# A change to a kernel

A Trainium2 kernel in Tile for eight cores. Each change is traced through the code before it is run; then its result is given, and at the end why.

## The inputs

From the reference program:

~~~python
kernel_name = 'mk_adj_resnorm_d2_adj_512_10e2f9'
_drawn_inputs = setup_float32
def setup_float32(seed: int = 0):
    np.random.seed(seed)
    _w = jnp.asarray
    def _rec_inputs():
        import jax
        import jax.numpy as jnp
        _gk = jax.random.key(0)
        x = -0.0005207 + 1.001 * jax.random.normal(jax.random.fold_in(_gk, 1), (16, 1024, 512), jnp.float32)
        _w = (1.0 + jnp.arange(1024, dtype=jnp.float32)) ** -0.5
        _w = _w / _w.mean()
        _pij = jnp.clip(0.015625 * _w[:, None] * _w[None, :], 0.0, 1.0)
        _a = jax.random.uniform(jax.random.fold_in(_gk, 2), (16, 1024, 1024)) < _pij
        _a = jnp.logical_or(_a, jnp.eye(1024, dtype=bool))
        _af = _a.astype(jnp.float32)
        adj = _af
        return x, adj
    x, adj = _rec_inputs()
    def _L0_gnn_setup():
        import jax, jax.numpy as jnp
        import numpy as np
        N = 4096
        F_IN = 512
        UNITS = 64
        HEADS = 8
        NEG_BIG = -10000000000.0
        key = jax.random.key(0)
        ks = jax.random.split(key, 7)
        X = jax.random.normal(ks[0], (1, N, F_IN), dtype=jnp.float32)
        A = (jax.random.uniform(ks[1], (1, N, N)) < 0.008).astype(jnp.float32)
        A = jnp.maximum(A, jnp.eye(N, dtype=jnp.float32)[None])
        glorot = lambda k, shp: jax.random.uniform(k, shp, jnp.float32, -1.0, 1.0) * jnp.sqrt(6.0 / (shp[-2] + shp[-1]))
        W = glorot(ks[2], (HEADS, F_IN, UNITS))
        b = jnp.zeros((HEADS, UNITS), dtype=jnp.float32)
        a_self = glorot(ks[3], (HEADS, UNITS, 1))[..., 0]
        a_neigh = glorot(ks[4], (HEADS, UNITS, 1))[..., 0]
        return {'X': X, 'A': A, 'W': W, 'b': b, 'a_self': a_self, 'a_neigh': a_neigh}
    _L0_gnn_all = _L0_gnn_setup()
    _L0_gnn_in = {k: v for k, v in _L0_gnn_all.items() if k in ('W', 'b', 'a_self', 'a_neigh', )}
    del _L0_gnn_all
    def _L1_gnn_setup():
        import jax, jax.numpy as jnp
        import numpy as np
        EPS = 1e-06
        key = jax.random.key(0)
        k1, k2, k3 = jax.random.split(key, 3)
        B, N, F, O = (8, 4096, 512, 512)
        x = jax.random.normal(k1, (B, N, F), dtype=jnp.float32)
        adj = jax.random.uniform(k2, (B, N, N), dtype=jnp.float32)
        W = jax.random.normal(k3, (O, 2 * F), dtype=jnp.float32) * (1.0 / np.sqrt(2 * F))
        return {'x': x, 'adj': adj, 'W': W}
    _L1_gnn_all = _L1_gnn_setup()
    _L1_gnn_in = {k: v for k, v in _L1_gnn_all.items() if k in ('W', )}
    del _L1_gnn_all
    return {
        "x": x,
        "adj": adj,
        "L0_gnn_W": _L0_gnn_in["W"],
        "L0_gnn_b": _L0_gnn_in["b"],
        "L0_gnn_a_self": _L0_gnn_in["a_self"],
        "L0_gnn_a_neigh": _L0_gnn_in["a_neigh"],
        "L1_gnn_W": _L1_gnn_in["W"],
    }
def setup_float32(seed=0):
    import zlib
    import numpy as np
    out = dict(_drawn_inputs(seed))
    spreads = {'L0_gnn_b': (0.0, 0.1)}
    factors = {}
    for name, (base, spread) in spreads.items():
        noise = np.random.default_rng([zlib.crc32(name.encode()), seed]).standard_normal(out[name].shape)
        drawn = base * np.exp(spread * noise) if base else spread * noise
        out[name] = jnp.asarray(drawn.astype(out[name].dtype))
    for name, factor in factors.items():
        out[name] = (out[name] * factor).astype(out[name].dtype)
    return out
def setup_inputs():
    return {k: jnp.asarray(v).astype(jnp.bfloat16) for k, v in setup_float32(0).items()}
~~~

## The kernel

This version passes the check below. Lines that stand in the diff are not repeated here, as marked.

~~~python
from concourse import mybir, bass
from concourse.libnrt import PhysicalAddress, get_dma_mask_from_physical, logical_to_physical_core_id
from concourse.masks import make_identity
bf16 = mybir.dt.bfloat16
f32 = mybir.dt.float32
ALU = mybir.AluOpType
AF = mybir.ActivationFunctionType
ENG = mybir.EngineType
# ... lines 9 to 15 stand in the diff
    n, m = len(main), len(side)
    k = 0
    for i, c in enumerate(main):
        c()
        due = m if end <= start else int(m * min(1.0, max(0.0, ((i + 1) / n - start) / (end - start))) + 1e-9)
        while k < due:
            side[k]()
            k += 1
    while k < m:
        side[k]()
        k += 1
def input_shard_spec():
    c = ("core_a", "core_b", "hbm")
    return {"x": (c, None, None), "adj": (c, None, None)}
def order_after(tc, later, earlier):
    tc.add_manual_dep(later.ins, earlier.ins.name,
                      mybir.DependencyInfo(mybir.DependencyClass.NoSync, mybir.DependencyReason.DATA),
                      reason="first matmul of the bank clears it")
def kernel(tc, ins, outs):
    nc = tc.nc
    x_d, adj_d, out = ins["x"], ins["adj"], outs[0]
    W0_d, b_d, as_d, an_d, W1_d = (ins["L0_gnn_W"], ins["L0_gnn_b"], ins["L0_gnn_a_self"], ins["L0_gnn_a_neigh"],
                                   ins["L1_gnn_W"])
# ... lines 39 to 45 stand in the diff
        tc.sbuf_pool(name="work", bufs=2) as wp,
        tc.sbuf_pool(name="small", bufs=4) as sp,
        tc.psum_pool(name="pg", bufs=4) as pg,
        tc.psum_pool(name="po", bufs=4) as po,
    ):
        ident = cp.tile([128, 128], bf16, name="ident")
        make_identity(nc, ident[:])
        ones = cp.tile([128, 128], bf16, name="ones")
        G.memset(ones[:], 1.0)
        eps_t = cp.tile([128, 1], f32, name="eps")
        G.memset(eps_t[:], 1e-5)
        brow = cp.tile([1, H * U], bf16, name="brow")
        a_s = cp.tile([128, 4], bf16, name="a_s")
        a_n = cp.tile([128, 4], bf16, name="a_n")
        ablk = cp.tile([128, 72], bf16, name="ablk")
        W0 = cp.tile([128, KT, H, U], bf16, name="W0")
        x_t = [bp.tile([128, NT, F], bf16, name="x%d" % g) for g in range(NG)]
        def load_x(g, eng):
            for q in range(2):
                eng.dma_start(out=x_t[g][:, 4 * q:4 * q + 4, :],
                              in_=x_d[g, 512 * q:512 * q + 512, :].rearrange("(t p) f -> p t f", p=128))
        a_nat = {}
        def load_a(g, eng):
            for ib in range(NT):
                a_nat[g, ib] = wp.tile([128, N], bf16, name="anat", bufs=10)
                eng.dma_start(out=a_nat[g, ib][:], in_=adj_d[g, ib * 128:ib * 128 + 128, :])
        nc.scalar.dma_start(out=a_s[:], in_=as_d[:, :].rearrange("(a b) u -> (b u) a", b=2))
        nc.scalar.dma_start(out=a_n[:], in_=an_d[:, :].rearrange("(a b) u -> (b u) a", b=2))
        for kt in range(KT):
            nc.scalar.dma_start(out=W0[:, kt, :, :],
# ... lines 76 to 87 stand in the diff
            G.tensor_copy(out=ablk[64 * b:64 * b + 64, 8 + b:8 + b + 55:18], in_=a_n[64 * b:64 * b + 64, :])
        W0T = wp.tile([128, 4, F], bf16, name="TD", bufs=4)
        for hp in range(4):
            ps = pg.tile([128, F], bf16, name="g")
            for kt in range(KT):
# ... lines 93 to 98 stand in the diff
            for hp in range(4):
                mm = T_.matmul(ps[:, kt, :], lhsT=W0T[:, hp, kt * 128:kt * 128 + 128],
                               rhs=ablk[:, 16 * hp:16 * hp + 16], start=first is None, stop=kt == 3 and hp == 3)
                if first is not None:
# ... lines 103 to 167 stand in the diff
                    T_.matmul(ps[:], lhsT=xT[g][:, kt, jt * 128:jt * 128 + 128], rhs=W0[:, kt, :, :], start=False,
# ... lines 169 to 195 stand in the diff
                st[b] = mm
            def part(q):
                if q == 0 and kind == "P":
                    st["dg"] = wp.tile([128, NT, 128], bf16, name="diag")
                    for ib in range(NT):
# ... lines 201 to 207 stand in the diff
                    if kind == "P":
                        for hf in range(2):
                            M = pg.tile([128, 512], f32, name="g")
                            for ib in range(4):
                                T_.matmul(M[:, ib * 128:ib * 128 + 128],
                                          lhsT=a_nat[g, 4 * hf + ib][:, jt * 128:jt * 128 + 128],
                                          rhs=st["dg"][:, 4 * hf + ib, :], start=ib == 0, stop=ib == 3)
                            S.activation(out=Tt[:, e, 512 * hf:512 * hf + 512], in_=M[:], func=AF.Relu,
                                         bias=nw_[g][:, jt, h:h + 1])
                    elif kind == "M":
                        S.activation(out=Tt[:, e, :], in_=R_[g, h][:], func=AF.Relu, bias=nw_[g][:, jt, h:h + 1])
                    else:
                        V.tensor_scalar(out=Tt[:, e, :], in0=R_[g, h][:], scalar1=w_[g][:, jt, h:h + 1],
                                        scalar2=None, op0=ALU.max)
                if kind != "P":
                    V.tensor_tensor(out=Tt[:], in0=Tt[:], in1=AT[g][:, 2 * q:2 * q + 2, :], op=ALU.mult)
                for e in range(2):
                    jt = 2 * q + e
# ... lines 226 to 352 stand in the diff
            c()
        send(tc, nc, out, recv, ot)
def send(tc, nc, out, recv, ot):
    npc = NG * NT
    tiles = [ot[g][t] for g in range(NG) for t in range(NT)]
    with tc.collective(replica_groups=[list(range(8))], shared_outs=[recv[:, :, :, :]], sems=npc // 2) as cc:
        for arm in tc.SwitchCoreId([ENG.Pool, ENG.SP], n=256):
            r = arm.logical % 8
            base = arm.logical - r
            me = int(arm) % 128
            dst = logical_to_physical_core_id(base, arm.node_id_4, trn_type="TRN2")
            if r:
                pa = PhysicalAddress.from_phys(dst, node_id=arm.node_id_4)
                mask = get_dma_mask_from_physical(me, dst)
                for i in range(npc):
                    cc.remote_dma(recv[r - 1, i], tiles[i][:, :], remote_sem=cc.sems[i // 2], pid=pa.pnc,
                                  routing_id=pa.rid, dma_engine_mask=mask)
            else:
                cc.wait_entry_barrier(synchronizes=[recv[:, :, :, :]])
                n = 0
                for k in range(1, 8):
                    src = logical_to_physical_core_id(base + k, arm.node_id_4, trn_type="TRN2")
                    n += bin(get_dma_mask_from_physical(src, dst)).count("1")
                for i in range(0, npc, 2):
                    for t in (i, i + 1):
                        nc.sync.dma_start(out=out[t // 8, (t % 8) * 128:(t % 8) * 128 + 128, :], in_=tiles[t][:, :])
                    cc.wait_inc(cc.sems[i // 2], 2 * n, acquire=[recv[:, i:i + 2]])
                    for t in (i, i + 1):
                        nc.sync.dma_start(out=out[2 + t // 8:16:2, (t % 8) * 128:(t % 8) * 128 + 128, :],
                                          in_=recv[:, t])
~~~

## The check

Each version is built for the chip and then run in the instruction-level simulator with its race detector on. The run must end, and the outputs must be finite and agree with the reference within bounds. A version can fail by a data race, a semaphore race, a deadlock, NaN or inf, wrong values, a read of memory that it has not written, or a refusal by the build. The simulator fills memory that was never written with NaN and refuses most reads of bytes that still belong to an earlier tile. Tile gives a tile its slot at its first write; tiles of one tag take their slots in the order in which the code first writes them, while other ready work may be reordered; a deadlock over slots is found when the kernel is built.

## Change 1, to the kernel above

~~~diff
--- before.py
+++ after.py
@@ -9,7 +9,8 @@
 N, F, H, U = 1024, 512, 8, 64
 NT, KT = N // 128, F // 128
 NG = 2
-TYPES = {0: "DDDDPPPP", 1: "DDDDMMMM"}
+TYPES = {0: "DPDPDPDP", 1: "DMDMDMDM"}
+BOUND = 50.0
 def heads_of(g, kinds):
     return [h for h in range(H) if TYPES[g][h] in kinds]
 def merge(main, side, start=0.0, end=1.0):
@@ -39,7 +40,7 @@
     V, S, G, T_ = nc.vector, nc.scalar, nc.gpsimd, nc.tensor
     recv = nc.dram_tensor("recv", [7, NG * NT, 128, F], bf16)
     r_dram = nc.dram_tensor("r_rows", [NG, H, N], bf16)
-    deg_dram = nc.dram_tensor("deg_rows", [NG, 1, N], bf16)
+    n_dram = nc.dram_tensor("n_rows", [NG, H, N], f32)
     with (
         tc.sbuf_pool(name="const", bufs=1) as cp,
         tc.sbuf_pool(name="big", bufs=1) as bp,
@@ -76,12 +77,12 @@
                                 in_=W0_d[:, kt * 128:kt * 128 + 128, :].rearrange("h p u -> p h u"))
         nc.scalar.dma_start(out=brow[:], in_=b_d[:, :].rearrange("(o h) u -> o (h u)", o=1))
         load_x(0, nc.sync)
+        load_x(1, nc.sync)
         load_a(0, nc.sync)
-        W1n = [wp.tile([128, 2, 2 * F], bf16, name="TP", bufs=4) for _ in range(2)]
+        W1n = [wp.tile([128, 2, 2 * F], bf16, name="TD", bufs=4) for _ in range(2)]
         for q in range(2):
             nc.sync.dma_start(out=W1n[q][:],
                               in_=W1_d[256 * q:256 * q + 256, :].rearrange("(t p) f -> p t f", p=128))
-        load_x(1, nc.sync)
         G.memset(ablk[:], 0.0)
         for b in range(2):
             G.tensor_copy(out=ablk[64 * b:64 * b + 64, b:b + 55:18], in_=a_s[64 * b:64 * b + 64, :])
@@ -93,6 +94,7 @@
                 T_.transpose(ps[:, kt * 128:kt * 128 + 128], W0[:, kt, 2 * hp:2 * hp + 2, :], ident[:])
             V.tensor_copy(out=W0T[:, hp, :], in_=ps[:])
         Wa = cp.tile([128, KT, 16], bf16, name="Wa")
+        Wl = cp.tile([128, KT, 16], bf16, name="Wl")
         ps = pg.tile([128, KT, 16], f32, name="g")
         first = None
         for kt in range(KT):
@@ -103,65 +105,137 @@
                     order_after(tc, mm, first)
                 first = mm
         V.tensor_copy(out=Wa[:], in_=ps[:])
+        V.tensor_tensor(out=Wl[:], in0=ps[:], in1=Wa[:], op=ALU.subtract)
         xT, w_, nw_, v1_, v_, r_, AT, fv, fb, R_ = {}, {}, {}, {}, {}, {}, {}, {}, {}, {}
-        def prep_chunks(g):
+        top = cp.tile([128, NG], f32, name="top")
+        def prep(g):
             xT[g] = bp.tile([128, KT, N], bf16, name="xT", bufs=2)
-            def tr(q):
+            for q in range(4):
                 ps = pg.tile([128, KT, 256], bf16, name="g")
                 for it in range(2):
                     for kt in range(KT):
                         T_.transpose(ps[:, kt, it * 128:it * 128 + 128],
                                      x_t[g][:, 2 * q + it, kt * 128:kt * 128 + 128], ident[:])
                 (S.copy if q % 2 else V.tensor_copy)(out=xT[g][:, :, 256 * q:256 * q + 256], in_=ps[:])
-            def scal():
-                ps = pg.tile([128, NT, 16], f32, name="g")
-                prev = None
-                for it in range(NT):
-                    for kt in range(KT):
-                        mm = T_.matmul(ps[:, it, :], lhsT=xT[g][:, kt, it * 128:it * 128 + 128], rhs=Wa[:, kt, :],
-                                       start=prev is None, stop=it == NT - 1 and kt == KT - 1)
+            ps = pg.tile([128, NT, 16], f32, name="g")
+            prev = None
+            for it in range(NT):
+                for kt in range(KT):
+                    mm = T_.matmul(ps[:, it, :], lhsT=xT[g][:, kt, it * 128:it * 128 + 128], rhs=Wa[:, kt, :],
+                                   start=prev is None, stop=it == NT - 1 and kt == KT - 1)
+                    if prev is not None:
+                        order_after(tc, mm, prev)
+                    prev = mm
+            V.tensor_reduce(out=top[:, g:g + 1], in_=ps[:], axis=mybir.AxisListType.XY, op=ALU.max,
+                            apply_absolute_value=True)
+            sc = cp.tile([128, NT, 16], f32, name="sc%d" % g)
+            V.tensor_scalar(out=sc[:], in0=ps[:], scalar1=BOUND, scalar2=-BOUND, op0=ALU.min, op1=ALU.max)
+            r_[g] = cp.tile([128, NT, H], bf16, name="r%d" % g)
+            w_[g] = cp.tile([128, NT, H], f32, name="w%d" % g)
+            v1_[g] = cp.tile([128, NT, H], f32, name="v1%d" % g)
+            v_[g] = cp.tile([128, NT, H], f32, name="v%d" % g)
+            nw_[g] = cp.tile([128, NT, H], f32, name="nw%d" % g)
+            S.activation(out=r_[g][:], in_=sc[:, :, 0:8], func=AF.Exp, scale=-0.8)
+            S.activation(out=w_[g][:], in_=sc[:, :, 8:16], func=AF.Exp, scale=0.8)
+            S.activation(out=v1_[g][:], in_=sc[:, :, 8:16], func=AF.Exp, scale=0.2)
+            V.tensor_tensor(out=v_[g][:], in0=w_[g][:], in1=v1_[g][:], op=ALU.mult)
+            V.tensor_scalar(out=nw_[g][:], in0=w_[g][:], scalar1=-1.0, scalar2=None, op0=ALU.mult)
+            rr = wp.tile([H, N], bf16, name="rr", bufs=1)
+            ps = pg.tile([H, N], bf16, name="g")
+            for it in range(NT):
+                T_.transpose(ps[:, it * 128:it * 128 + 128], r_[g][:, it, :], ident[:])
+            S.copy(out=rr[:], in_=ps[:])
+            nc.gpsimd.dma_start(out=r_dram[g], in_=rr[:])
+        def load_r(g):
+            for h in range(H):
+                if TYPES[g][h] != "P":
+                    R_[g, h] = wp.tile([128, N], bf16, name="R", bufs=6)
+                    nc.gpsimd.dma_start(out=R_[g, h][:], in_=r_dram[g, h:h + 1, :].broadcast_to([128, N]))
+        def exact_attention(g):
+            sn = cp.tile([128, NT, 16], f32, name="sn")
+            ps = pg.tile([128, NT, 16], f32, name="g")
+            prev = None
+            for it in range(NT):
+                for kt in range(KT):
+                    for Wp in (Wa, Wl):
+                        mm = T_.matmul(ps[:, it, :], lhsT=xT[g][:, kt, it * 128:it * 128 + 128], rhs=Wp[:, kt, :],
+                                       start=prev is None, stop=it == NT - 1 and kt == KT - 1 and Wp is Wl)
                         if prev is not None:
                             order_after(tc, mm, prev)
                         prev = mm
-                r_[g] = cp.tile([128, NT, H], bf16, name="r%d" % g)
-                w_[g] = cp.tile([128, NT, H], f32, name="w%d" % g)
-                v1_[g] = cp.tile([128, NT, H], f32, name="v1%d" % g)
-                v_[g] = cp.tile([128, NT, H], f32, name="v%d" % g)
-                nw_[g] = cp.tile([128, NT, H], f32, name="nw%d" % g)
-                S.activation(out=r_[g][:], in_=ps[:, :, 0:8], func=AF.Exp, scale=-0.8)
-                S.activation(out=w_[g][:], in_=ps[:, :, 8:16], func=AF.Exp, scale=0.8)
-                S.activation(out=v1_[g][:], in_=ps[:, :, 8:16], func=AF.Exp, scale=0.2)
-                V.tensor_tensor(out=v_[g][:], in0=w_[g][:], in1=v1_[g][:], op=ALU.mult)
-                V.tensor_scalar(out=nw_[g][:], in0=w_[g][:], scalar1=-1.0, scalar2=None, op0=ALU.mult)
-                rr = wp.tile([H, N], bf16, name="rr", bufs=1)
-                ps = pg.tile([H, N], bf16, name="g")
-                for it in range(NT):
-                    T_.transpose(ps[:, it * 128:it * 128 + 128], r_[g][:, it, :], ident[:])
-                S.copy(out=rr[:], in_=ps[:])
-                nc.gpsimd.dma_start(out=r_dram[g], in_=rr[:])
-                for h in order_of(g):
-                    if TYPES[g][h] != "P":
-                        R_[g, h] = wp.tile([128, N], bf16, name="R", bufs=6)
-                        nc.gpsimd.dma_start(out=R_[g, h][:], in_=r_dram[g, h:h + 1, :].broadcast_to([128, N]))
-            return [lambda q=q: tr(q) for q in range(4)] + [scal]
+            V.tensor_copy(out=sn[:], in_=ps[:])
+            for h in range(H):
+                nc.sync.dma_start(out=n_dram[g, h].rearrange("(t p) -> p t", p=128), in_=sn[:, :, 8 + h])
+            for h in range(H):
+                fh = sp.tile([128, NT, U], bf16, name="hb")
+                for jt in range(NT):
+                    ps = pg.tile([128, U], f32, name="g")
+                    T_.matmul(ps[:], lhsT=ones[0:1, :], rhs=brow[:, h * U:h * U + U], start=True, stop=False)
+                    for kt in range(KT):
+                        T_.matmul(ps[:], lhsT=xT[g][:, kt, jt * 128:jt * 128 + 128], rhs=W0[:, kt, h, :], start=False,
+                                  stop=kt == KT - 1)
+                    V.tensor_copy(out=fh[:, jt, :], in_=ps[:])
+                nb = wp.tile([128, N], f32, name="TP", bufs=4)
+                nc.sync.dma_start(out=nb[:], in_=n_dram[g, h:h + 1, :].broadcast_to([128, N]))
+                with tc.For_i(0, NT, 1) as it:
+                    am = wp.tile([128, N], bf16, name="TP", bufs=4)
+                    nc.sync.dma_start(out=am[:], in_=adj_d[g, bass.ds(it * 128, 128), :])
+                    e = wp.tile([128, N], f32, name="TD", bufs=4)
+                    mk = wp.tile([128, N], f32, name="TD", bufs=4)
+                    p = wp.tile([128, N], bf16, name="TP", bufs=4)
+                    pT = wp.tile([128, NT, 128], bf16, name="TP", bufs=4)
+                    one = sp.tile([128, 4], f32, name="one")
+                    V.tensor_copy(out=one[:, 0:1].unsqueeze(2), in_=sn[:, bass.ds(it, 1), h:h + 1])
+                    S.activation(out=e[:], in_=nb[:], func=AF.Identity, bias=one[:, 0:1])
+                    V.scalar_tensor_tensor(out=e[:], in0=e[:], scalar=0.2, in1=e[:], op0=ALU.mult, op1=ALU.max)
+                    V.tensor_scalar(out=mk[:], in0=am[:], scalar1=1e10, scalar2=-1e10, op0=ALU.mult, op1=ALU.add)
+                    V.tensor_tensor(out=e[:], in0=e[:], in1=mk[:], op=ALU.add)
+                    V.tensor_reduce(out=one[:, 1:2], in_=e[:], axis=mybir.AxisListType.X, op=ALU.max, negate=True)
+                    S.activation(out=p[:], in_=e[:], func=AF.Exp, bias=one[:, 1:2], accum_out=one[:, 2:3])
+                    V.reciprocal(out=one[:, 3:4], in_=one[:, 2:3])
+                    ps = pg.tile([128, NT, 128], bf16, name="g")
+                    for jt in range(NT):
+                        T_.transpose(ps[:, jt, :], p[:, jt * 128:jt * 128 + 128], ident[:])
+                    V.tensor_copy(out=pT[:], in_=ps[:])
+                    ps = pg.tile([128, U], f32, name="g")
+                    for jt in range(NT):
+                        T_.matmul(ps[:], lhsT=pT[:, jt, :], rhs=fh[:, jt, :], start=jt == 0, stop=jt == NT - 1)
+                    hb = sp.tile([128, 1, U], bf16, name="hx")
+                    V.tensor_scalar(out=hb[:, 0, :], in0=ps[:], scalar1=one[:, 3:4], scalar2=0.0, op0=ALU.mult,
+                                    op1=ALU.max)
+                    xs = x_t[g][:, bass.ds(it, 1), h * U:h * U + U]
+                    V.tensor_tensor(out=xs, in0=xs, in1=hb[:], op=ALU.add)
+        def guard():
+            bad = cp.tile([128, NG], bf16, name="bad")
+            V.tensor_scalar(out=bad[:], in0=top[:], scalar1=BOUND, scalar2=None, op0=ALU.is_gt)
+            ps = pg.tile([1, NG], f32, name="g")
+            T_.matmul(ps[:], lhsT=ones[:, 0:1], rhs=bad[:], start=True, stop=True)
+            cnt = cp.tile([1, 1], mybir.dt.int32, name="cnt")
+            tot = cp.tile([1, 1], f32, name="tot")
+            V.tensor_reduce(out=tot[:], in_=ps[:], axis=mybir.AxisListType.X, op=ALU.add)
+            V.tensor_copy(out=cnt[:], in_=tot[:])
+            val = nc.values_load(cnt[0:1, 0:1], min_val=0, max_val=128 * NG)
+            with tc.If(val > 0):
+                for g in range(NG):
+                    exact_attention(g)
+                for g in range(NG):
+                    V.memset(xT[g][:], 0.0)
+                V.memset(brow[:], 0.0)
         def at_chunks(g):
             AT[g] = bp.tile([128, NT, N], bf16, name="AT%d" % g)
             def tr(ib):
                 ps = pg.tile([128, NT, 128], bf16, name="g")
                 for jt in range(NT):
                     T_.transpose(ps[:, jt, :], a_nat[g, ib][:, jt * 128:jt * 128 + 128], ident[:])
-                (S.copy if ib % 2 else V.tensor_copy)(out=AT[g][:, :, ib * 128:ib * 128 + 128], in_=ps[:])
+                (V.tensor_copy if g == 0 and ib % 2 else S.copy)(out=AT[g][:, :, ib * 128:ib * 128 + 128], in_=ps[:])
             return [lambda ib=ib: tr(ib) for ib in range(NT)]
         def feat_chunks(g):
-            hb = heads_of(g, "PM")
-            nb = len(hb)
-            h0 = hb[0] if nb else 0
             fv[g] = bp.tile([128, NT, H, U + 1], bf16, name="fv", bufs=2)
-            fb[g] = bp.tile([128, NT, 4, U + 1], bf16, name="fb", bufs=2)
+            fb[g] = bp.tile([128, NT, 4, U + 2], bf16, name="fb", bufs=2)
+            G.memset(fb[g][:, :, :, U + 1:U + 2], 1.0)
             def one(jt):
                 V.tensor_copy(out=fv[g][:, jt, :, U:U + 1], in_=v1_[g][:, jt, :].unsqueeze(2))
-                if nb:
-                    V.tensor_copy(out=fb[g][:, jt, 0:nb, U:U + 1], in_=v_[g][:, jt, h0:h0 + nb].unsqueeze(2))
+                V.tensor_copy(out=fb[g][:, jt, :, U:U + 1], in_=v_[g][:, jt, 1:8:2].unsqueeze(2))
                 ps = pg.tile([128, H, U], f32, name="g")
                 T_.matmul(ps[:], lhsT=ones[0:1, :], rhs=brow[:], start=True, stop=False)
                 for kt in range(KT):
@@ -169,27 +243,18 @@
                               stop=kt == KT - 1)
                 V.tensor_tensor(out=fv[g][:, jt, :, 0:U], in0=ps[:],
                                 in1=v1_[g][:, jt, :].unsqueeze(2).broadcast_to([128, H, U]), op=ALU.mult)
-                if nb:
-                    V.tensor_tensor(out=fb[g][:, jt, 0:nb, 0:U], in0=ps[:, h0:h0 + nb, :],
-                                    in1=v_[g][:, jt, h0:h0 + nb].unsqueeze(2).broadcast_to([128, nb, U]),
-                                    op=ALU.mult)
+                V.tensor_tensor(out=fb[g][:, jt, :, 0:U], in0=ps[:, 1:8:2, :],
+                                in1=v_[g][:, jt, 1:8:2].unsqueeze(2).broadcast_to([128, 4, U]), op=ALU.mult)
             return [lambda jt=jt: one(jt) for jt in range(NT)]
-        def order_of(g):
-            d, p = heads_of(g, "D"), heads_of(g, "PM")
-            order = []
-            while d or p:
-                if d:
-                    order.append(d.pop(0))
-                if p:
-                    order.append(p.pop(0))
-            return order
+        rdeg, deg, uT = {}, {}, {}
         def head_chunks(g, h):
             kind = TYPES[g][h]
-            k = h - heads_of(g, "PM")[0] if kind != "D" else 0
+            k = h // 2
+            cols = U + 2 if h == 1 else U + 1
             st = {}
             def acc(it, lhsT, rhs, stop):
                 b = it // 4
-                mm = T_.matmul(st["O"][b][:, it % 4, :], lhsT=lhsT, rhs=rhs, start=b not in st,
+                mm = T_.matmul(st["O"][b][:, it % 4, 0:rhs.shape[-1]], lhsT=lhsT, rhs=rhs, start=b not in st,
                                stop=stop and it % 4 == 3)
                 if b in st:
                     order_after(tc, mm, st[b])
@@ -201,7 +266,7 @@
                         V.tensor_scalar(out=st["dg"][:, ib, :], in0=ident[:], scalar1=r_[g][:, ib, h:h + 1],
                                         scalar2=None, op0=ALU.mult)
                 if q == 0:
-                    st["O"] = [po.tile([128, 4, U + 1], f32, name="O") for _ in range(2)]
+                    st["O"] = [po.tile([128, 4, U + 2], f32, name="O") for _ in range(2)]
                 Tt = wp.tile([128, 2, N], bf16, name="TD" if kind == "D" else "TP", bufs=4)
                 for e in range(2):
                     jt = 2 * q + e
@@ -226,127 +291,135 @@
                     for it in range(NT):
                         sl = slice(it * 128, it * 128 + 128)
                         if kind != "D":
-                            acc(it, AT[g][:, jt, sl], fb[g][:, jt, k, :], False)
+                            acc(it, AT[g][:, jt, sl], fb[g][:, jt, k, 0:cols], False)
                         acc(it, Tt[:, e, sl], fv[g][:, jt, h, :], jt == NT - 1)
                 if q == 3:
                     O = st["O"]
                     rec = sp.tile([128, NT], f32, name="rec")
                     hb = sp.tile([128, NT, U], bf16, name="hb")
                     for b in range(2):
-                        V.reciprocal(out=rec[:, 4 * b:4 * b + 4].unsqueeze(2), in_=O[b][:, :, 64:65])
-                        V.scalar_tensor_tensor(out=hb[:, 4 * b:4 * b + 4, :], in0=O[b][:, :, 0:64], scalar=0.0,
-                                               in1=rec[:, 4 * b:4 * b + 4].unsqueeze(2).broadcast_to([128, 4, U]),
+                        bs = slice(4 * b, 4 * b + 4)
+                        V.reciprocal(out=rec[:, bs].unsqueeze(2), in_=O[b][:, :, 64:65])
+                        V.scalar_tensor_tensor(out=hb[:, bs, :], in0=O[b][:, :, 0:64], scalar=0.0,
+                                               in1=rec[:, bs].unsqueeze(2).broadcast_to([128, 4, U]),
                                                op0=ALU.max, op1=ALU.mult)
-                    V.tensor_tensor(out=x_t[g][:, :, h * U:h * U + U], in0=x_t[g][:, :, h * U:h * U + U],
-                                    in1=hb[:], op=ALU.add)
+                        xs = x_t[g][:, bs, h * U:h * U + U]
+                        V.tensor_tensor(out=xs, in0=xs, in1=hb[:, bs, :], op=ALU.add)
+                    if h == 1:
+                        deg[g] = cp.tile([128, NT], f32, name="deg%d" % g)
+                        rdeg[g] = cp.tile([128, NT], f32, name="rdeg%d" % g)
+                        for b in range(2):
+                            V.tensor_scalar(out=deg[g][:, 4 * b:4 * b + 4].unsqueeze(2), in0=O[b][:, :, 65:66],
+                                            scalar1=1e-6, scalar2=None, op0=ALU.max)
+                        V.reciprocal(out=rdeg[g][:], in_=deg[g][:])
             return [lambda q=q: part(q) for q in range(4)]
+        def u_transpose(g, kt):
+            if kt == 0:
+                uT[g] = bp.tile([128, KT, N], bf16, name="xT", bufs=2)
+            ps = pg.tile([128, N], bf16, name="g")
+            for it in range(NT):
+                T_.transpose(ps[:, it * 128:it * 128 + 128], x_t[g][:, it, kt * 128:kt * 128 + 128], ident[:])
+            S.copy(out=uT[g][:, kt, :], in_=ps[:])
         def att_chunks(g):
-            order, chunks = order_of(g), []
-            for i in range(0, H, 2):
-                two = [head_chunks(g, h) for h in order[i:i + 2]]
+            chunks = []
+            for kt in range(KT):
+                two = [head_chunks(g, h) for h in (2 * kt, 2 * kt + 1)]
                 for q in range(4):
                     for c in two:
                         chunks.append(c[q])
+                chunks.append(lambda kt=kt: u_transpose(g, kt))
             return chunks
         W1T = cp.tile([128, 8, F], bf16, name="W1T")
         def prep_w1():
+            sums = cp.tile([128, 8], f32, name="w1s")
+            junk = wp.tile([128, N], bf16, name="R", bufs=6)
+            for q in range(2):
+                for t in range(2):
+                    for hf in range(2):
+                        c = 4 * q + 2 * t + hf
+                        S.activation(out=junk[:, 0:F], in_=W1n[q][:, t, hf * F:hf * F + F], func=AF.Copy,
+                                     accum_out=sums[:, c:c + 1])
+            V.tensor_scalar(out=sums[:], in0=sums[:], scalar1=1.0 / F, scalar2=None, op0=ALU.mult)
+            for q in range(2):
+                for t in range(2):
+                    for hf in range(2):
+                        c = 4 * q + 2 * t + hf
+                        wsl = W1n[q][:, t, hf * F:hf * F + F]
+                        V.tensor_scalar(out=wsl, in0=wsl, scalar1=sums[:, c:c + 1], scalar2=None, op0=ALU.subtract)
             for kt in range(8):
                 ps = pg.tile([128, F], bf16, name="g")
                 for ob in range(4):
                     T_.transpose(ps[:, ob * 128:ob * 128 + 128], W1n[ob // 2][:, ob % 2, kt * 128:kt * 128 + 128], ident[:])
                 S.copy(out=W1T[:, kt, :], in_=ps[:])
-        degb, rdeg = {}, {}
-        def prep_deg(g):
-            degb[g] = bp.tile([128, N], bf16, name="degb", bufs=2)
-            rdeg[g] = cp.tile([128, NT], f32, name="rdeg%d" % g)
-            degc = cp.tile([128, NT], bf16, name="degc%d" % g)
-            degr = cp.tile([NT, 128], bf16, name="degr%d" % g)
-            ps = pg.tile([128, NT], f32, name="g")
-            first = None
-            for it in range(NT):
-                for jt in range(NT):
-                    mm = T_.matmul(ps[:, it:it + 1], lhsT=AT[g][:, jt, it * 128:it * 128 + 128], rhs=ones[:, 0:1],
-                                   start=first is None, stop=it == NT - 1 and jt == NT - 1)
-                    if first is not None:
-                        order_after(tc, mm, first)
-                    first = mm
-            V.tensor_scalar(out=rdeg[g][:], in0=ps[:], scalar1=1e-6, scalar2=None, op0=ALU.max)
-            V.tensor_copy(out=degc[:], in_=rdeg[g][:])
-            V.reciprocal(out=rdeg[g][:], in_=rdeg[g][:])
-            ps = pg.tile([NT, 128], bf16, name="g")
-            T_.transpose(ps[:], degc[:], ident[:])
-            V.tensor_copy(out=degr[:], in_=ps[:])
-            nc.gpsimd.dma_start(out=deg_dram[g].rearrange("o (t i) -> (o t) i", i=128), in_=degr[:])
-            nc.gpsimd.dma_start(out=degb[g][:], in_=deg_dram[g].broadcast_to([128, N]))
         def layer1_chunks(g, ot):
-            st = {}
-            def norm():
-                mv = sp.tile([128, NT, 2], f32, name="mv0", bufs=1)
-                for it in range(NT):
-                    bs = sp.tile([128, 6], f32, name="st")
-                    V.bn_stats(out=bs[:], in_=x_t[g][:, it, :])
-                    V.bn_aggr(out=mv[:, it, :], in_=bs[:])
-                rs = sp.tile([128, NT], f32, name="rs0", bufs=1)
-                nm = sp.tile([128, NT], f32, name="nm0", bufs=1)
-                S.activation(out=rs[:].unsqueeze(2), in_=mv[:, :, 1:2], func=AF.Sqrt, bias=eps_t[:])
-                V.reciprocal(out=rs[:], in_=rs[:])
-                V.scalar_tensor_tensor(out=nm[:].unsqueeze(2), in0=mv[:, :, 0:1], scalar=-1.0,
-                                       in1=rs[:].unsqueeze(2), op0=ALU.mult, op1=ALU.mult)
-                for it in range(NT):
-                    if it % 2:
-                        S.activation(out=x_t[g][:, it, :], in_=x_t[g][:, it, :], func=AF.Identity,
-                                     scale=rs[:, it:it + 1], bias=nm[:, it:it + 1])
-                    else:
-                        V.tensor_scalar(out=x_t[g][:, it, :], in0=x_t[g][:, it, :], scalar1=rs[:, it:it + 1],
-                                        scalar2=nm[:, it:it + 1], op0=ALU.mult, op1=ALU.add)
-                st["xd"] = bp.tile([128, KT, N], bf16, name="xT", bufs=2)
-                st["y"] = bp.tile([128, NT, F], bf16, name="fv", bufs=2)
-            def tr(q):
-                ps = pg.tile([128, KT, 256], bf16, name="g")
-                for it in range(2):
-                    for kt in range(KT):
-                        T_.transpose(ps[:, kt, it * 128:it * 128 + 128],
-                                     x_t[g][:, 2 * q + it, kt * 128:kt * 128 + 128], ident[:])
-                V.tensor_tensor(out=st["xd"][:, :, 256 * q:256 * q + 256], in0=ps[:],
-                                in1=degb[g][:, 256 * q:256 * q + 256].unsqueeze(1).broadcast_to([128, KT, 256]),
-                                op=ALU.mult)
-            def ymm(jt):
+            st = {"t1": {}}
+            def stats(b):
+                if b == 0:
+                    st["mv"] = sp.tile([128, NT, 2], f32, name="mv0", bufs=1)
+                    for n in ("rs", "sd", "dr", "q", "e1"):
+                        st[n] = sp.tile([128, NT], f32, name=n + "0", bufs=1)
+                mv = st["mv"]
+                bs = slice(4 * b, 4 * b + 4)
+                for it in range(4 * b, 4 * b + 4):
+                    bt = sp.tile([128, 6], f32, name="st")
+                    V.bn_stats(out=bt[:], in_=x_t[g][:, it, :])
+                    V.bn_aggr(out=mv[:, it, :], in_=bt[:])
+                sd, rs, dr, q, e1 = (st[n][:, bs] for n in ("sd", "rs", "dr", "q", "e1"))
+                S.activation(out=sd.unsqueeze(2), in_=mv[:, bs, 1:2], func=AF.Sqrt, bias=eps_t[:])
+                V.reciprocal(out=rs, in_=sd)
+                V.tensor_tensor(out=dr, in0=deg[g][:, bs], in1=rs, op=ALU.mult)
+                V.tensor_tensor(out=q, in0=rdeg[g][:, bs], in1=sd, op=ALU.mult)
+                V.tensor_scalar(out=e1.unsqueeze(2), in0=mv[:, bs, 1:2], scalar1=1e-5, scalar2=1e-5, op0=ALU.add,
+                                op1=ALU.mult)
+                if b == 1:
+                    st["y"] = bp.tile([128, NT, F], bf16, name="fv", bufs=2)
+            def proj(t, off):
                 ps = pg.tile([128, F], f32, name="g")
                 for kt in range(KT):
-                    T_.matmul(ps[:], lhsT=st["xd"][:, kt, jt * 128:jt * 128 + 128], rhs=W1T[:, KT + kt, :],
+                    T_.matmul(ps[:], lhsT=uT[g][:, kt, t * 128:t * 128 + 128], rhs=W1T[:, off + kt, :],
                               start=kt == 0, stop=kt == KT - 1)
-                S.activation(out=st["y"][:, jt, :], in_=ps[:], func=AF.Copy, scale=rdeg[g][:, jt:jt + 1])
+                return ps
+            def ymm(jt):
+                S.activation(out=st["y"][:, jt, :], in_=proj(jt, KT)[:], func=AF.Copy, scale=st["rs"][:, jt:jt + 1])
+            def z1mm(it):
+                st["t1"][it] = sp.tile([128, F], bf16, name="t1", bufs=4)
+                S.activation(out=st["t1"][it][:], in_=proj(it, 0)[:], func=AF.Copy, scale=st["dr"][:, it:it + 1])
             def zmm(it):
                 sl = slice(it * 128, it * 128 + 128)
                 ps = pg.tile([128, F], f32, name="g")
-                for kt in range(KT):
-                    T_.matmul(ps[:], lhsT=st["xd"][:, kt, sl], rhs=W1T[:, kt, :], start=kt == 0, stop=False)
+                T_.matmul(ps[:], lhsT=ident[:], rhs=st["t1"][it][:], start=True, stop=False)
                 for jt in range(NT):
                     T_.matmul(ps[:], lhsT=AT[g][:, jt, sl], rhs=st["y"][:, jt, :], start=False, stop=jt == NT - 1)
                 tt = sp.tile([128, F], bf16, name="tt", bufs=3)
-                S.activation(out=tt[:], in_=ps[:], func=AF.Relu, scale=rdeg[g][:, it:it + 1])
+                S.activation(out=tt[:], in_=ps[:], func=AF.Relu, scale=st["q"][:, it:it + 1])
                 V.tensor_tensor(out=tt[:], in0=tt[:], in1=x_t[g][:, it, :], op=ALU.add)
-                bs = sp.tile([128, 6], f32, name="st")
+                bt = sp.tile([128, 6], f32, name="st")
                 mv = sp.tile([128, 2], f32, name="mv1")
-                V.bn_stats(out=bs[:], in_=tt[:])
-                V.bn_aggr(out=mv[:], in_=bs[:])
+                V.bn_stats(out=bt[:], in_=tt[:])
+                V.bn_aggr(out=mv[:], in_=bt[:])
                 rs = sp.tile([128, 1], f32, name="rs1")
-                S.activation(out=rs[:], in_=mv[:, 1:2], func=AF.Sqrt, bias=eps_t[:])
+                S.activation(out=rs[:], in_=mv[:, 1:2], func=AF.Sqrt, bias=st["e1"][:, it:it + 1])
                 V.reciprocal(out=rs[:], in_=rs[:])
                 V.tensor_scalar(out=ot[it][:, :], in0=tt[:], scalar1=mv[:, 0:1], scalar2=rs[:], op0=ALU.subtract,
                                 op1=ALU.mult)
-            return ([norm] + [lambda q=q: tr(q) for q in range(4)] + [lambda t=t: ymm(t) for t in range(NT)]
-                    + [lambda t=t: zmm(t) for t in range(NT)])
+            z1 = [lambda t=t: z1mm(t) for t in range(NT)]
+            z2 = [lambda t=t: zmm(t) for t in range(NT)]
+            mixed = z1[:4] + [c for t in range(4) for c in (z2[t], z1[t + 4])] + z2[4:]
+            return [lambda: stats(0), lambda: stats(1)] + [lambda t=t: ymm(t) for t in range(NT)] + mixed
         ot = {0: [wp.tile([128, F], bf16, name="ot%d" % i, bufs=1) for i in range(NT)]}
-        for c in prep_chunks(0) + at_chunks(0) + feat_chunks(0):
+        prep(0)
+        prep(1)
+        for c in at_chunks(0):
             c()
+        guard()
+        load_r(0)
         load_a(1, nc.sync)
-        side = [prep_w1] + prep_chunks(1) + [lambda: prep_deg(0)] + at_chunks(1)
-        att0 = att_chunks(0)
-        side_f = feat_chunks(1)
-        merge(att0, side + side_f + [lambda: prep_deg(1)], 0.0, 0.9)
-        l1 = layer1_chunks(0, ot[0])
-        merge(att_chunks(1), l1, 0.0, 0.75)
+        load_r(1)
+        side = feat_chunks(0) + [prep_w1] + at_chunks(1) + feat_chunks(1)
+        for c in side[:8]:
+            c()
+        merge(att_chunks(0), side[8:], 0.1, 0.9)
+        merge(att_chunks(1), layer1_chunks(0, ot[0]), 0.0, 0.75)
         ot1 = [wp.tile([128, 4, F], bf16, name="TD", bufs=4) for _ in range(2)]
         ot[1] = [ot1[i // 4][:, i % 4, :] for i in range(NT)]
         for c in layer1_chunks(1, ot[1]):
~~~

### Trace

1. Hunks in order.
 - Head kinds alternate D with P (g=0) or M (g=1); `BOUND` is new.
 - `n_dram` replaces `deg_dram`.
 - `load_x(1)` moves earlier; `W1n` moves from tag TP to TD.
 - `Wl` is the residual of `Wa`.
 - `prep` runs straight through; it adds `top` and clamped `sc`.
 - `load_r` is split out (tag R, 6 slots).
 - `exact_attention` and `guard` are new: an `If` with loops.
 - `fb` and `O` widen to 66 columns.
 - `deg`/`rdeg` come from head 1; `u_transpose` uses tag xT.
 - `prep_w1` centres W1 and writes `junk` in tag R.
 - `layer1_chunks` works on unnormalised `x_t`.
 - The driver is reordered.

2. PSUM accumulation in `O`. `[128, 4, 66]` f32 is 1056 bytes, inside one 2 KiB bank. For h=1, jt=0, it=0, the first matmul is the `fb` one with `cols` = 66 and `start=b not in st` true. By the Trainium skill's PSUM page this clears the bank's bits; it=1..3 find clear bits and overwrite, and it=4 starts bank b=1. The `fv` matmul then adds to columns 0:65. At jt=7 column 65 holds the sum over j of `AT` times 1.0, which is the degree. Is column 65 written before `deg` reads it? Head 1 is P or M in both groups, so the `fb` branch runs, and `G.memset(fb[g][:, :, :, U + 1:U + 2], 1.0)` fills the ones. D heads read only 0:65.

3. Index `k = h // 2`: heads 1, 3, 5, 7 give 0..3, matching `ps[:, 1:8:2, :]` and `v_[g][:, jt, 1:8:2]`.

4. Layer 1 algebra. With rows of each W1 half centred, u·Wc equals (u − mean)·W. `y` is rs·u·W2c; `t1` is deg·rs·u·W1c; the identity matmul adds it to A·y. Scale `q` = sd/deg gives sd·relu(z), since sd > 0. Adding u yields sd times the wanted sum plus a row constant, which the final normalisation removes. Its epsilon becomes 1e-5·(var + 1e-5), and `e1` computes exactly that. Values agree up to bf16 rounding.

5. `u_transpose(g, kt)` reads columns kt·128..+128, heads 2kt and 2kt+1. It is appended after the four q rounds of those heads, so it follows both additions into `x_t`. Tag xT holds xT0, xT1, uT0, uT1 in two slots: uT0 needs xT0's last reader, `feat_chunks(0)`, in `side[:8]`; uT1 needs `feat_chunks(1)`, merged into group 0. Both precede it.

6. Is the guarded branch taken? W is uniform to ±0.102, variance 0.0035; times 512 gives feature variance about 1.8. The `a` vectors (limit 0.304, variance 0.031) over 64 give score variance about 3.5, deviation 1.9. Maxima near 9 stay below 50, so `cnt` is 0 and the clamp changes nothing. The branch must still build.

7. Slots in the branch. TP: `nb`, `am`, `p`, `pT` make four tiles for four slots; `am`, `p` and `pT` end within the trip, `nb` with the head. TD: `W1n` holds two until `prep_w1`, `W0T` is finished, and `e` and `mk` take two: four again. `sn` has one slot, used for g=0, then g=1. `e` is f32 `[128, 1024]`, 4096 bytes, the size of the old TD tile. Operands: transposes go bf16 to bf16, DVE ops take at most one PSUM input, GpSimd touches no PSUM.

8. Tag R. `load_r(0)` writes four tiles, `load_r(1)` eight, and `junk` comes thirteenth with six slots. `junk` therefore needs seven releases: four of g=0 and heads 0, 1, 2 of g=1. Could that close a cycle? Those g=1 heads need AT[1], whose PSUM tiles of tag g stand in the code after or beside `prep_w1`'s tiles. If an unready tag-g tile blocked every later one, `prep_w1`'s transposes, waiting on `junk`, would hold back `at_chunks(1)` and the loop would close.

9. That reading is tested on the version known to pass. There "anat" has 10 slots for 16 tiles, and `a_nat[0, *]` is read by P head 7, in the last eight of 32 chunks. By chunk 24 the merge has already placed all eight `at_chunks(1)` (24·25/32/0.9 ≈ 20 side chunks). But `a_nat[1, 2]` needs no release by head 7: group 1 has no P head, so `a_nat[1, 0]` ends with its transposes in `at_chunks(1)` and frees a slot. Strict blocking would not deadlock that version over this tile. So that version does not settle whether an unready tag-g tile bars ready later ones; what follows assumes that it does not.

10. Under that assumption step 8 unwinds. Group 0 needs TD (two free slots), TP, po and R, none of them from `prep_w1`. Then `a_nat[0, *]` is freed, AT[1] is built, and g=1 heads 0, 1, 2 run with `fv[1]`, `AT[1]` and two TD slots. R frees, `junk` is written, `W1T` follows. Only `layer1_chunks` needs `W1T`, and attention of group 1 needs nothing from it. No cycle is left then, though the margin rests on step 9's assumption.

11. fv: y0 follows fv0's last use in group 0, y1 follows fv1. t1: four slots; `mixed` uses one before writing the fifth. diag: each pair of group 0 has one P head. The single-slot statistics of g=1 follow the last `zmm` of g=0.

12. SBUF: big about 90.6 KB, work 79.9 KB, constants near 18 KB, small near 12 KB; about 201,000 of about 212,800 bytes. Removed `degb` (4096) pays for `t1` (4096).

13. DRAM: `r_dram` keeps its write-then-read pattern. `n_dram` lives only in the untaken branch. `top` has both columns written by `prep(0)` and `prep(1)` before `guard` reads it.

14. Weighing. No wrong value, unwritten read or illegal operand was found. The riskiest new access is `junk` in tag R behind twelve row tiles; what closes it, under step 9's assumption, is that `at_chunks(1)` and `feat_chunks(1)` read nothing from `W1T`. If tag order blocks harder than step 9 assumes, a slot deadlock at build would come first. The forecast is a pass, with deadlock as the main alternative.

Verdict before the run: it passes the check (chance of passing: 62 in 100).

### Result

The version deadlocked.

~~~text
concourse.bass_interp.DeadlockException: Deadlock detected!
Tile anat_2415 (needed by I-2416, InstDMACopy from kernel.py::72) is waiting for a slot of tag 'anat' (without tag= or offset=, a tile's tag is its name) of pool 'work' (bufs=10); all of that tag's slots are held by anat_139, anat_141, anat_143, anat_145, anat_147, anat_149, anat_151, anat_153, anat_2411, anat_2413.
Tile diag_3399 (needed by I-3400, InstTensorScalarPtr from kernel.py::266) is waiting for a slot of tag 'diag' (without tag= or offset=, a tile's tag is its name) of pool 'work' (bufs=2); all of that tag's slots are held by diag_2552, diag_2992.
Tile TD_670 (needed by I-521, BassTileConditionalBlock from kernel.py::218) is waiting for a slot of tag 'TD' (without tag= or offset=, a tile's tag is its name) of pool 'work' (bufs=4); only 2 of that tag's slots are held (by TD_155, TD_156), but this control-flow block can't start until as many are free as its body uses.
Tile R_2431 (needed by I-2432, InstDMACopy from kernel.py::153) is waiting for a slot of tag 'R' (without tag= or offset=, a tile's tag is its name) of pool 'work' (bufs=6); all of that tag's slots are held by R_2403, R_2405, R_2407, R_2409, R_2427, R_2429.
If the tiles on a line above must be live at the same time, raise bufs= for their tag or give some of them another tag.
Core 0, ins I-2418, InstDMACopy from kernel.py::72 deadlocked waiting for instruction I-2416, InstDMACopy from kernel.py::72 to start in instruction I-2418
Core 0, ins I-2420, InstDMACopy from kernel.py::72 deadlocked waiting for instruction I-2418, InstDMACopy from kernel.py::72 to start in instruction I-2420
Core 0, ins I-2434, InstDMACopy from kernel.py::153 deadlocked waiting for instruction I-2432, InstDMACopy from kernel.py::153 to start in instruction I-2434
Core 0, ins I-2436, InstDMACopy from kernel.py::153 deadlocked waiting for instruction I-2434, InstDMACopy from kernel.py::153 to start in instruction I-2436
[cut]
~~~

## Trying a fix

The decisive line is TD_670: the block at line 218, the guard's `If`, cannot start while TD_155 and TD_156, the two `W1n` tiles, leave only two of four TD slots free. Those tiles end in `prep_w1`, which the change queues after `guard()`. Its `junk` follows twelve row tiles in tag R; six are held and R_2431 waits. Group 0's D heads must release rows, but their TD tiles and feature matmuls follow the block, so the circle closes. diag_3399 waits on group 0's stalled P heads, and anat_2415 on those or on `at_chunks(1)`, stalled too. Moving `W1n` to TD, with `prep_w1` behind the guard, set it off. This repair empties TD before the block; running `prep_w1` first also puts `junk` ahead of every row tile and needs no space. The message is cut.

~~~diff
--- before.py
+++ after.py
@@ -412,9 +412,10 @@
         for c in at_chunks(0):
             c()
+        prep_w1()
         guard()
         load_r(0)
         load_a(1, nc.sync)
         load_r(1)
-        side = feat_chunks(0) + [prep_w1] + at_chunks(1) + feat_chunks(1)
+        side = feat_chunks(0) + at_chunks(1) + feat_chunks(1)
         for c in side[:8]:
             c()
~~~

`prep_w1` needs only loaded weights, `ident`, PSUM and a free R slot, so both `W1n` tiles end before the block and all four TD slots come free. `side[:8]` is still `feat_chunks(0)`, and no buffer grows. The remaining risk is what the block hid: the nested loops need three TP slots beside `nb`, and the third load of `a_nat[1, *]` waits for the transposes of `at_chunks(1)` to free a slot. A pass is somewhat likelier than a second fault. Chance of passing: 66 in 100.

The patched version passed the check.

The pass confirms that emptying TD before the `If` block breaks the ring; the patched version was not run on a chip. It cures the fault and keeps every part of the change. It gives up only the overlap of `prep_w1` with group 0's attention, since the guard's TD tiles now follow the centring and transposes of W1. How many free TD slots the block needs, beyond two, stays unproven. Emptying TD is one repair, not the only possible one: the message also names another tag. Nor was the move to TD by itself decisive: the body uses `nb`, `am`, `p` and `pT` in the four slots of TP, so `W1n` left there, with `prep_w1` behind the guard, would have held slots that the block needs as well.

## Why change 1 failed

Tile starts a control-flow block only when each tag in its body has as many free slots as the body uses beside those that its tiles already hold; the message states this of TD. A tile whose slot the block needs must therefore have its last reader free of anything that waits for the block. Before the change no such block stood ahead of `prep_w1`, so the wait of `W1n` for `prep_w1` held no block back.

On a chip. The build stops while the instructions are being ordered, so no program exists and nothing reaches a chip.

The trace in hindsight. Step 7 went wrong: "`e` and `mk` take two: four again." It assumed that two free slots admit the block while `W1n` keeps the other two. It never joined that count to step 8, where `junk` waits on R.

Step 8 asked only whether tag g closes a loop, and step 10 concluded "Group 0 needs TD (two free slots)" without placing the `If` block before group 0. In the driver `guard()` precedes `load_r(0)` and `side`, which holds `prep_w1`, and the block writes `x_t`, `xT` and `brow`, so group 0's attention stays behind it. Listing the TD holders at `guard()` with their last readers would have shown this.

Step 6 was right that the untaken branch must still build. Step 9 counts 25 side chunks where the old driver has 24, which leaves its figure at 20. The patched version, in which `junk` comes first in R, does not test step 10's unwinding of that wait. Step 14 named deadlock as the alternative, but through tag order alone.

To carry over. When a change adds a Tile control-flow block, list for each tag in its body the tiles held before it and trace their last readers: if a release lies behind work that depends on the block, the build can deadlock even though the branch is never taken. A tag with as many free slots as the body has tiles live in one trip may still be too few, as TD was here.
